# A change to a kernel

A Trainium2 kernel in raw Bass. Each change is traced through the code before it is run; then its result is given, and at the end why.

## The inputs

The reference program's inputs, by name, type and shape:

~~~text
x: float32 [8, 512, 256]
cond_256: float32 [8, 64]
L0_cond_attn_gamma_w: float32 [256, 64]
L0_cond_attn_beta_w: float32 [256, 64]
L0_cond_W_q: float32 [256, 256]
L0_cond_W_k: float32 [256, 256]
L0_cond_W_v: float32 [256, 256]
L0_cond_W_o: float32 [256, 256]
L0_cond_attn_alpha_w: float32 [256, 64]
L0_cond_ffn_gamma_w: float32 [256, 64]
L0_cond_ffn_beta_w: float32 [256, 64]
L0_cond_gate_w: float32 [1024, 256]
L0_cond_hidden_w: float32 [1024, 256]
L0_cond_out_w: float32 [256, 1024]
L0_cond_out_b: float32 [256]
L0_cond_ffn_alpha_w: float32 [256, 64]
L1_cond_weight: float32 [256]
L1_cond_bias: float32 [256]
L1_cond_lin_w: float32 [256, 64]
L1_cond_lin_b: float32 [256]
~~~

## The kernel

This version passes the check below. Parts that the changes do not touch are left out, as marked.

~~~python
from contextlib import ExitStack
import concourse.bass as bass
from concourse import mybir
F32 = mybir.dt.float32
F32R = mybir.dt.float32r
ALU = mybir.AluOpType
ACT = mybir.ActivationFunctionType
AX = mybir.AxisListType
P = 128
B = 8
T = 512
D = 256
KC = D // P
TT = T // P
NH = 16
DH = D // NH
HG = 4
NG = NH // HG
DT = 64
HID = 4 * D
JC = HID // P
EPS_RMS = 1e-6
EPS_LN = 1e-5
SCALE = (NH / D) ** 0.5
UNITS = NG * TT
NU = B * UNITS
DS = T * NH // 2 // P
HT = T // 2
PIECES = 12
PIECE_AT = 2
GH_AT = 28
LAG = 2
NE = 2 * B * JC
LAST = GH_AT + LAG + NE + 6
SCHEDULE = (("MT", 1, 0), ("TR", 1, 1), ("FT", 1, -2), ("Q", 0, 1), ("K", 0, 1), ("MT", 2, 0), ("WO", 0, -1),
            ("WO", 1, -1), ("MT", 3, 0), ("FT", 0, -1), ("V", 0, 1), ("Q", 1, 1), ("K", 1, 1), ("MT", 0, 1),
            ("V", 1, 1), ("TR", 0, 2))
PRO = [("COEF", 0, 0), ("TR", 0, 0), ("TR", 1, 0), ("Q", 0, 0), ("K", 0, 0), ("Q", 1, 0), ("K", 1, 0), ("V", 0, 0),
       ("V", 1, 0), ("TAB", 0, 0), ("MT", 0, 0), ("TR", 0, 1)]
def job_at(n):
    kind, i, d = SCHEDULE[n % UNITS]
    b = n // UNITS + d
    return (kind, i, b) if n >= 0 and 0 <= b < B else None
JOBS = PRO + [job_at(n) for n in range(LAST) if job_at(n)]
JOB_NO = {job: no + 1 for no, job in enumerate(JOBS)}
def f_evac_at(hf):
    return GH_AT + LAG + JC * (hf + 1)
SC = sorted([(f_evac_at(hf), 0, ("F", hf)) for hf in range(2 * B)]
            + [(n + 1, 1, job_at(n)) for n in range(LAST) if job_at(n) and job_at(n)[0] == "WO"])
SC_NO = {what: no + 1 for no, (_, _, what) in enumerate(SC)}
def build(nc, dram):
    with ExitStack() as ctx:
        def sb(name, shape, dt=F32):
            return ctx.enter_context(nc.sbuf_tensor(name, shape, dt))
        def ps(name, shape):
            return ctx.enter_context(nc.psum_tensor(name, shape, F32))
        def sem(name):
            return ctx.enter_context(nc.semaphore(name))
# ... lines 59 to 69 left out
        w2 = sb("w2", [P, D])
# ... lines 71 to 83 left out
        xr = sb("xr", [P, 2, TT, D])
# ... lines 85 to 90 left out
        sc = sb("sc", [P, 2, D])
# ... lines 92 to 95 left out
        act_y = sb("act_y", [P, 3, HT])
        a_hi = sb("a_hi", [P, 4, HT], F32R)
        a_lo = sb("a_lo", [P, 4, HT], F32R)
        tab_a = sb("tab_a", [P, 2, D])
        tab_b = sb("tab_b", [P, 2, D])
# ... lines 101 to 106 left out
        mv = sb("mv", [P, 2, 2])
        centre = sb("centre", [P, 2])
        rstd3 = sb("rstd3", [P, 2])
# ... lines 110 to 122 left out
        stack_d = nc.dram_tensor("stack_scratch", (2, 2, HG, P * T), F32, kind="Internal").ap()
        o_d = nc.dram_tensor("out_scratch", (2, 2, P, T), F32, kind="Internal").ap()
        tab_d = nc.dram_tensor("table_scratch", (4, B, D), F32, kind="Internal").ap()
        r_d = nc.dram_tensor("reciprocal_scratch", (2, P * DS), F32, kind="Internal").ap()
# ... lines 127 to 139 left out
        s_full = sem("s_full"); p_r = sem("p_r"); av_done = sem("av_done")
        o_r = sem("o_r"); o_w = sem("o_w"); den_in = sem("den_in"); oc_in = sem("oc_in")
        rec_r = sem("rec_r"); rec_w = sem("rec_w"); rec_in = sem("rec_in")
        omul_r = sem("omul_r"); ohi_r = sem("ohi_r"); olo_r = sem("olo_r")
        job_full = sem("job_full"); sc_r = sem("sc_r"); x_add = sem("x_add")
        xr_in = [[sem(f"xr_in{h}{u}") for u in range(2)] for h in range(2)]
        sq2 = sem("sq2"); rstd2_r = sem("rstd2_r"); fx_r = sem("fx_r"); bias_r = sem("bias_r")
        n2_hi_r = sem("n2_hi_r"); yf_r = sem("yf_r"); n2_lo_r = sem("n2_lo_r")
        gh_full = sem("gh_full"); t_r = sem("t_r"); s_r = sem("s_r"); y_r = sem("y_r")
        a_hi_r = sem("a_hi_r"); a_lo_r = sem("a_lo_r"); f_done = sem("f_done")
        stat_r = sem("stat_r"); mv_r = sem("mv_r"); centre_r = sem("centre_r"); rstd3_r = sem("rstd3_r")
        z_r = sem("z_r"); out_w = [[sem(f"out_w{h}{u}") for u in range(2)] for h in range(2)]
        def max_pair(mp):
            return (ps_m, ps_s)[mp % 2] if mp < 2 * JC else ps_m
        def gh_bank(e):
            if e < NU - GH_AT:
                return ps_g[:]
            return (ps_g[:], ps_s[:, 0], ps_m[:, 0])[e % 3]
        def gh_bank_user(e):
            if e < NU - GH_AT:
                return e - 1
            before = [d for d in range(e) if (0 if d < NU - GH_AT else d % 3) == e % 3]
            return before[-1] if before else None
        block = ctx.enter_context(nc.Block())
        @block.sync
        def _(sp):
            sp.dma_start(xa[:], dram["x"][0]).then_inc(xa_in, 16)
            sp.dma_start(cond[0:DT, :], dram["cond"]).then_inc(small_in, 16)
            for i, name in enumerate(("gamma1", "beta1", "gamma2", "beta2")):
                sp.dma_start(ada_w[0:DT, i, :], dram[name]).then_inc(small_in, 16)
            for i, name in ((4, "out_b"), (5, "l1_w"), (6, "l1_b")):
                sp.dma_start(tab_rows[:, i, :], dram[name].partition_broadcast(B)).then_inc(rows_in, 16)
            sp.dma_start(w2[:], dram["l1_w"].partition_broadcast(P)).then_inc(w2_in, 16)
            sp.wait_ge(consts, 5)
            for c in range(2):
# ... lines 175 to 189 left out
            def stack_read(b, g):
                c = g // 2
                for u in range(2):
                    sp.wait_ge(scr_w[u], 48 * (2 * b + c + 1))
                if b > 0:
                    sp.wait_ge(s_full, 2 * (UNITS * (b - 1) + TT * (g + 1)))
                for i, dst in enumerate((qs, ks)):
                    src = stack_d[i, c, 2 * (g % 2):2 * (g % 2) + 2].rearrange("j (r n) -> r j n", n=T)
                    sp.dma_start(dst[:, g].bitcast(F32), src).then_inc(stack_in[g], 16)
# ... lines 199 to 227 left out
            def rec_read(b, c):
# ... lines 229 to 231 left out
                sp.dma_start(d_c[:], r_d[c].rearrange("(h r n) -> h r n", r=1, n=T)
                             .broadcast_to([NH // 2, DH, T])).then_inc(rec_in, 16)
            def load_piece(w):
                if w >= 4:
                    sp.wait_ge(piece_lo, w - 3)
                if w < 8:
                    h, k, i = w // 4, w // 2 % 2, w % 2
                    src = dram[("gate", "hidden")[i]].rearrange("(k p) n -> k p n", p=P)[k][:, T * h:T * h + T]
                    dst = piece[:, w % 4]
                else:
                    src = dram["out_w"].rearrange("(m j p) n -> m p j n", j=2, p=P)[w - 8]
                    dst = piece[:, w % 4].rearrange("p (j n) -> p j n", j=2)
                sp.dma_start(dst, src).then_inc(piece_in[w % 4], 16)
            def load_xa(b):
                sp.wait_ge(xhat_r, TT * b)
                sp.dma_start(xa[:], dram["x"][b]).then_inc(xa_in, 16)
            def load_xr(b, h):
                if b < 2:
                    sp.wait_ge(piece_lo, PIECES)
                else:
                    sp.wait_ge(out_w[h][b % 2], 16 * (b // 2))
                sp.dma_start(xr[:, b % 2, 2 * h:2 * h + 2], dram["x"][b][:, 2 * h:2 * h + 2, :]).then_inc(xr_in[h][b % 2], 16)
            def load_tab_a(b):
                if b > 0:
                    sp.wait_ge(bias_r, 2 * b)
                sp.dma_start(tab_a[:], tab_d[0:2, b, :].partition_broadcast(P)).then_inc(tab_a_in, 16)
            def load_tab_b(b):
                if b > 0:
                    sp.wait_ge(z_r, 8 * b)
                sp.dma_start(tab_b[:], tab_d[2:4, b, :].partition_broadcast(P)).then_inc(tab_b_in, 16)
            def store(b, h):
                sp.wait_ge(z_r, 4 * (2 * b + h + 1))
                sp.dma_start(dram["out"][b][:, 2 * h:2 * h + 2, :], xr[:, b % 2, 2 * h:2 * h + 2]).then_inc(out_w[h][b % 2], 16)
            for c in range(2):
                for q in (2 * c, 2 * c + 1):
                    stack_write(0, q)
                for g in (2 * c, 2 * c + 1):
                    stack_read(0, g)
            max_rows(0, 0)
            sp.wait_ge(tab_p, 4)
            sp.wait_ge(tab_c, 4)
            sp.dma_start(tab_d.rearrange("k b n -> b k n"), tab_rows[:, 0:4]).then_inc(tab_w, 16)
            sp.wait_ge(tab_w, 16)
            for w in range(4):
                load_piece(w)
            load_xa(2)
            def unit(n):
                b, u = n // UNITS, n % UNITS
                def at(k, d):
                    return u == k and 0 <= b + d < B
                if PIECE_AT <= n < PIECE_AT + PIECES - 4:
                    load_piece(n - PIECE_AT + 4)
                if at(0, 0) and b > 0:
                    stack_read(b, 3)
                if at(0, -1):
                    o_write(b - 1, 3)
                if at(1, -1):
                    o_read(b - 1, 1)
                if at(1, 0):
                    max_rows(b, 1)
                if at(2, -3):
                    store(b - 3, 1)
                if at(2, -2):
                    load_tab_b(b - 2)
                if at(3, -1):
                    rec_write(b - 1, 1)
                    rec_read(b - 1, 1)
                    load_xr(b - 1, 1)
                if at(4, 1):
                    stack_write(b + 1, 0)
                if at(4, 0):
                    o_write(b, 0)
                if at(5, 1):
                    stack_write(b + 1, 1)
                if at(6, 0):
                    max_rows(b, 2)
                if at(6, 1):
                    stack_read(b + 1, 0)
                if at(8, 1):
                    stack_read(b + 1, 1)
                if at(8, 0):
                    o_write(b, 1)
                if at(9, 0):
                    o_read(b, 0)
                    max_rows(b, 3)
                if at(11, 0):
                    rec_write(b, 0)
                    rec_read(b, 0)
                if at(12, 1):
                    stack_write(b + 1, 2)
                if at(12, -2):
                    store(b - 2, 0)
                if at(12, 0):
                    o_write(b, 2)
                if at(13, 1):
                    stack_write(b + 1, 3)
                if at(13, 0):
                    load_xr(b, 0)
                if at(14, 1):
                    max_rows(b + 1, 0)
                    stack_read(b + 1, 2)
                if at(15, 3):
                    load_xa(b + 3)
                if at(15, 0):
                    load_tab_a(b)
            for n in range(LAST):
                unit(n)
            for h in range(2):
                for u in range(2):
                    sp.wait_ge(out_w[h][u], 16 * (B // 2))
        @block.gpsimd
        def _(pool):
            for i, name in ((4, "alpha1"), (5, "alpha2"), (6, "lin_w")):
                pool.dma_start(ada_w[0:DT, i, :], dram[name]).then_inc(table_w_in, 16)
            pool.dma_start(ada_w[DT:DT + 1, 6, :], dram["lin_b"].rearrange("(a n) -> a n", a=1)).then_inc(table_w_in, 16)
# ... lines 347 to 353 left out
            roots = [0]
            def root(out, var, eps, made):
                roots[0] += 1
                pool.tensor_scalar(out, var, eps, None, ALU.add).then_inc(eps_r, 1)
                pool.wait_ge(eps_r, roots[0])
                pool.tensor_tensor(out, out, minus_half[:, 0:out.shape[1]], ALU.pow).then_inc(made, 1)
            def root1(b):
                pool.wait_ge(sq1, TT * (b + 1))
                if b > 1:
                    pool.wait_ge(xhat_r, TT * (b - 1))
                root(rstd1[:, b % 2], ss1[:, b % 2], EPS_RMS, rstd1_r)
# ... lines 365 to 370 left out
            def v_copy(b, g):
                pool.wait_ge(v_st_r, 2 * (b + 1))
                if b > 0:
                    pool.wait_ge(av_done, UNITS * (b - 1) + TT * (g + 1))
                pool.tensor_copy(v[:, g, :, :, 0:DH], v_st[:, :, g * HG * DH:(g + 1) * HG * DH]
                                 .rearrange("p t (i d) -> p t i d", d=DH)).then_inc(v_c, 1)
            def piece_low(w):
                pool.wait_ge(piece_hi, w + 1)
                if w < 8:
                    h, k, i = w // 4, w // 2 % 2, w % 2
                    hi, lo = gh_hi[:, k, i, T * h:T * h + T], gh_lo[:, k, i, T * h:T * h + T]
                else:
                    rows = slice(2 * (w - 8), 2 * (w - 8) + 2)
                    hi, lo = (a[:, rows].rearrange("p j n -> p (j n)") for a in (ow_hi, ow_lo))
                pool.tensor_tensor(lo, piece[:, w % 4], hi.bitcast(F32), ALU.subtract).then_inc(piece_lo, 1)
            def a_low(e):
                pool.wait_ge(a_hi_r, e + 1)
                if e >= 4:
                    pool.wait_ge(f_done, e - 3)
                pool.tensor_tensor(a_lo[:, e % 4, :], act_y[:, e % 3, :], a_hi[:, e % 4, :].bitcast(F32), ALU.subtract)\
                    .then_inc(a_lo_r, 1)
            def o_norm(b, c):
                k = 2 * b + c
                pool.wait_ge(oc_in, 16 * (k + 1))
                pool.wait_ge(rec_in, 16 * (k + 1))
                pool.tensor_tensor(o_c[:], o_c[:], d_c[:], ALU.mult).then_inc(omul_r, 1)
            def o_low(b, c):
                pool.wait_ge(ohi_r, 2 * b + c + 1)
                pool.tensor_tensor(on_lo[:, c, :], o_c[:], on_hi[:, c, :].bitcast(F32), ALU.subtract).then_inc(olo_r, 1)
            def add_to_x(what):
                b, h = (what[1] // 2, what[1] % 2) if what[0] == "F" else (what[2], what[1])
                pool.wait_ge(sc_r, SC_NO[what])
                if what[0] == "WO":
                    pool.wait_ge(xr_in[h][b % 2], 16 * (b // 2 + 1))
                else:
                    pool.wait_ge(bias_r, 2 * b + h + 1)
                xs = xr[:, b % 2, 2 * h:2 * h + 2]
                pool.tensor_tensor(xs, xs, sc[:], ALU.add).then_inc(x_add, 1)
            def norm2(b, h):
                hf = 2 * b + h
                pool.wait_ge(sq2, 2 * (hf + 1))
                root(rstd2[:, h], ss2[:, h], EPS_RMS, rstd2_r)
                pool.wait_ge(rstd2_r, hf + 1)
                if hf > 0:
                    pool.wait_ge(n2_lo_r, 2 * hf)
                for t in range(2):
                    pool.tensor_scalar(fx[:, t, :], xr[:, b % 2, 2 * h + t], rstd2[:, h, t:t + 1], None, ALU.mult)\
                        .then_inc(fx_r, 1)
            def add_bias(b, h):
                hf = 2 * b + h
                pool.wait_ge(fx_r, 2 * (hf + 1))
                pool.wait_ge(tab_a_in, 16 * (b + 1))
                xs = xr[:, b % 2, 2 * h:2 * h + 2]
                pool.tensor_tensor(xs, xs, tab_a[:, 1:2, :].broadcast_to([P, 2, D]), ALU.add).then_inc(bias_r, 1)
            def n2_low(b, h):
                hf = 2 * b + h
                for k in range(KC):
                    pool.wait_ge(yf_r, 2 * hf + k + 1)
                    pool.tensor_tensor(n2_lo[:, h, k, :], y_f[:, k, :], n2_hi[:, h, k, :].bitcast(F32), ALU.subtract)\
                        .then_inc(n2_lo_r, 1)
            def moments(b, h):
                hf = 2 * b + h
                pool.wait_ge(mv_r, 2 * (hf + 1))
                pool.tensor_scalar(centre[:], mv[:, :, 0], -1.0, None, ALU.mult).then_inc(centre_r, 1)
                root(rstd3[:], mv[:, :, 1], EPS_LN, rstd3_r)
            def normalise(b, h):
                hf = 2 * b + h
                pool.wait_ge(centre_r, hf + 1)
                pool.wait_ge(rstd3_r, hf + 1)
                for t in range(2):
                    xs = xr[:, b % 2, 2 * h + t]
                    pool.tensor_scalar(xs, xs, centre[:, t:t + 1], rstd3[:, t:t + 1], ALU.add, ALU.mult).then_inc(z_r, 1)
            def weigh(b, h):
                hf = 2 * b + h
                if hf == 0:
                    pool.wait_ge(w2_r, 1)
                pool.wait_ge(z_r, 4 * hf + 2)
                xs = xr[:, b % 2, 2 * h:2 * h + 2]
                pool.tensor_tensor(xs, xs, w2[:].unsqueeze(1).broadcast_to([P, 2, D]), ALU.mult).then_inc(z_r, 1)
                pool.wait_ge(z_r, 4 * hf + 3)
                pool.wait_ge(tab_b_in, 16 * (b + 1))
                pool.tensor_tensor(xs, xs, tab_b[:, 1:2, :].broadcast_to([P, 2, D]), ALU.add).then_inc(z_r, 1)
            root1(0)
            pool.memset(v[:, :, :, :, DH:32], 1.0).then_inc(consts, 1)
# ... lines 455 to 459 left out
            pool.wait_ge(w2_in, 16)
            pool.tensor_tensor(w2[:], w2[:], w2[:], ALU.mult).then_inc(w2_r, 1)
            pool.wait_ge(rows_in, 48)
            pool.wait_ge(tab_c, 4)
            pool.tensor_tensor(tab_rows[:, 1], tab_rows[:, 1], tab_rows[:, 4], ALU.mult).then_inc(tab_p, 1)
            for m, (row, op) in enumerate(((6, ALU.add), (5, ALU.mult), (6, ALU.add))):
                pool.tensor_tensor(tab_rows[:, 3], tab_rows[:, 3], tab_rows[:, row], op).then_inc(tab_p, 1)
                pool.wait_ge(tab_p, m + 2)
            def unit(n):
                b, u = n // UNITS, n % UNITS
                e = n - GH_AT - 1
                def at(k, d):
                    return u == k and 0 <= b + d < B
                if at(0, -3):
                    moments(b - 3, 1)
                    normalise(b - 3, 1)
                if at(1, -3):
                    weigh(b - 3, 1)
                if at(4, -1):
                    o_norm(b - 1, 1)
                if at(9, -1):
                    norm2(b - 1, 0)
                if at(10, -2):
                    moments(b - 2, 0)
                    normalise(b - 2, 0)
                if at(10, 2):
                    root1(b + 2)
                if at(12, -1):
                    norm2(b - 1, 1)
                if at(13, 0):
                    o_norm(b, 0)
                if 0 <= e < NE:
                    a_low(e)
                if PIECE_AT <= n < PIECE_AT + PIECES:
                    piece_low(n - PIECE_AT)
                if at(0, 1):
                    n_low(b + 1, 0)
                if at(1, 0) and b > 0:
                    v_copy(b, 3)
                if at(2, 1):
                    n_low(b + 1, 1)
                if at(3, -2):
                    n2_low(b - 2, 1)
                if at(5, -1):
                    o_low(b - 1, 1)
                if at(6, -2):
                    add_to_x(("F", 2 * (b - 2)))
                if at(7, -1):
                    add_to_x(("WO", 0, b - 1))
                if at(8, -1):
                    add_to_x(("WO", 1, b - 1))
                if at(9, -1):
                    add_bias(b - 1, 0)
                if at(10, -1):
                    n2_low(b - 1, 0)
                if at(11, -2):
                    weigh(b - 2, 0)
                if at(13, -1):
                    add_bias(b - 1, 1)
                if at(14, 0):
                    o_low(b, 0)
                if at(14, -2):
                    add_to_x(("F", 2 * (b - 2) + 1))
                if at(15, 1):
                    for g in range(NG - 1):
                        v_copy(b + 1, g)
            for n in range(LAST):
                unit(n)
        @block.scalar
        def _(act):
            for i, (name, arrived) in enumerate((("wq", wqk_in), ("wk", wqk_in), ("wv", wvo_in), ("wo", wvo_in))):
                act.dma_start(w_raw[:, :, i, :], dram[name].rearrange("(k p) n -> p k n", p=P)).then_inc(arrived, 16)
            squared = [0]
            def square(x, out, made):
                squared[0] += 1
                if squared[0] > 1:
                    act.wait_ge(sq1, sum_sq[0])
                    act.wait_ge(sq2, sum_sq[1])
                act.activation(junk[:], x, ACT.Square, scale=1.0 / DH, accum_out=out).then_inc(made, 1)
                sum_sq[0 if made is sq1 else 1] += 1
            sum_sq = [0, 0]
# ... lines 541 to 546 left out
            def square2(b, h, t):
                if t == 0:
                    act.wait_ge(x_add, SC_NO["WO", h, b])
                    if b > 0:
                        act.wait_ge(rstd2_r, 2 * (b - 1) + h + 1)
                square(xr[:, b % 2, 2 * h + t], ss2[:, h, t:t + 1], sq2)
            def norm1(b, t):
# ... lines 554 to 556 left out
                act.activation(nx[:, :, t, :], xa[:, t, :].rearrange("p (k n) -> p k n", k=KC), ACT.Copy,
                               scale=rstd1[:, b % 2, t:t + 1]).then_inc(xhat_r, 1)
            def y_copy(b, k, bank):
                act.wait_ge(job_full, JOB_NO["TR", k, b])
                act.activation(n_hi[:, k, :], bank, ACT.Identity, scale=coef[:, 0, k, b:b + 1], bias=coef[:, 1, k, b:b + 1])\
                    .then_inc(n_hi_r, 1)
# ... lines 563 to 570 left out
            def v_evac(b, w, bank):
                act.wait_ge(job_full, JOB_NO["V", w, b])
                if b > 0:
                    act.wait_ge(v_c, NG * b)
                act.activation(v_st[:, 2 * w:2 * w + 2].rearrange("p t n -> p (t n)"), bank, ACT.Copy).then_inc(v_st_r, 1)
# ... lines 576 to 592 left out
            def exps(n, h):
                act.wait_ge(s_full, 2 * n + h + 1)
                if n == 0 and h == 0:
                    act.wait_ge(w_lo_r, 3)
                if n == 1 and h == 0:
                    act.wait_ge(job_full, JOB_NO["TAB", 0, 0])
                if n > 1 and h == 0:
                    act.wait_ge(av_done, n - 1)
                act.activation(prob[:, n % 2, 2 * h:2 * h + 2, :], ps_s[:], ACT.Exp, scale=SCALE).then_inc(p_r, 1)
            def o_evac(b, g):
                n = NG * b + g
                act.wait_ge(av_done, TT * (n + 1))
                if n > 0:
                    act.wait_ge(o_w, 16 * n)
                act.activation(o_raw[:], ps_o[:], ACT.Copy).then_inc(o_r, 1)
            def o_high(b, c):
                act.wait_ge(omul_r, 2 * b + c + 1)
                if b > 0:
                    act.wait_ge(job_full, JOB_NO["WO", 1, b - 1])
                act.activation(on_hi[:, c, :], o_c[:], ACT.Copy).then_inc(ohi_r, 1)
            def tanh(e):
                act.wait_ge(gh_full, e + 1)
                if e >= 2:
                    act.wait_ge(y_r, e - 1)
                act.activation(gate_t[:, e % 2, :], gh_bank(e)[:, 0:HT], ACT.Tanh, scale=0.5).then_inc(t_r, 1)
            def a_high(e):
                act.wait_ge(y_r, e + 1)
                if e >= 4:
                    act.wait_ge(f_done, e - 3)
                act.activation(a_hi[:, e % 4, :], act_y[:, e % 3, :], ACT.Copy).then_inc(a_hi_r, 1)
            def piece_high(w):
                act.wait_ge(piece_in[w % 4], 16 * (w // 4 + 1))
                if w < 8:
                    h, k, i = w // 4, w // 2 % 2, w % 2
                    hi = gh_hi[:, k, i, T * h:T * h + T]
                else:
                    hi = ow_hi[:, 2 * (w - 8):2 * (w - 8) + 2].rearrange("p j n -> p (j n)")
                act.activation(hi, piece[:, w % 4], ACT.Copy).then_inc(piece_hi, 1)
            def evac(job):
                kind, i, b = job
                if kind == "TR":
                    y_copy(b, i, ps_j[:])
                elif kind in "QK":
                    qk_high(b, 2 * i + "QK".index(kind), ps_j[:])
                elif kind == "V":
                    v_evac(b, i, ps_j[:])
                elif kind == "MT":
                    max_high(b, i)
                elif kind == "FT":
                    yf_copy(b, i)
# ... lines 643 to 663 left out
            act.activation(tab_rows[:, 1], ps_g[0:B, D:2 * D], ACT.Copy).then_inc(tab_c, 1)
            act.activation(tab_rows[:, 2], ps_g[0:B, D:2 * D], ACT.Copy, scale=0.5).then_inc(tab_c, 1)
            act.activation(tab_rows[:, 3], ps_o[0:B, 0:D], ACT.Tanh).then_inc(tab_c, 1)
            for t in range(TT):
                norm1(1, t)
            max_high(0, 0)
            act.wait_ge(pad_written, 64)
            def unit(n):
                b, u = n // UNITS, n % UNITS
                e = n - GH_AT
                def at(k, d):
                    return u == k and 0 <= b + d < B
                if n < NU:
                    exps(n, 0)
                if u == 0 and 0 < n <= NU:
                    o_evac(b - 1, 3)
                elif u % TT == 0 and 0 < n < NU:
                    o_evac(b, u // TT - 1)
                if 0 <= e - 1 < NE:
                    a_high(e - 1)
                if n == 0:
                    evac(("TR", 0, 1))
                elif job_at(n - 1):
                    evac(job_at(n - 1))
                if at(5, -1):
                    o_high(b - 1, 1)
                if at(14, 0):
                    o_high(b, 0)
                if n < NU:
                    exps(n, 1)
                if 0 <= e < NE:
                    tanh(e)
                if PIECE_AT <= n < PIECE_AT + PIECES:
                    piece_high(n - PIECE_AT)
                if 4 <= u < 8 and 0 <= b + 2 < B:
                    square1(b + 2, u - 4)
                if 11 <= u < 15 and 0 <= b + 2 < B:
                    norm1(b + 2, u - 11)
                if at(8, -1):
                    square2(b - 1, 0, 0)
                    square2(b - 1, 0, 1)
                if at(9, -1):
                    square2(b - 1, 1, 0)
                if at(10, -1):
                    square2(b - 1, 1, 1)
# ... lines 709 to 711 left out
        def _(dve):
            def w_low(n, low, high, src):
                dve.wait_ge(w_hi_r, n)
                dve.tensor_tensor(low, src, high.bitcast(F32), ALU.subtract).then_inc(w_lo_r, 1)
            def qk_low(b, q, bank):
                u = q % 2
                dve.wait_ge(qk_hi_r, 4 * b + q + 1)
                dve.tensor_tensor(qk_lo[:, u, :], bank, qk_hi[:, u, :].bitcast(F32), ALU.subtract).then_inc(qk_lo_r, 1)
            def max_low(b, g):
                n = NG * b + g
                dve.wait_ge(m_hi_r, n + 1)
                dve.scalar_tensor_tensor(out=m_hl[:, 1, :], in0=ps_j[0:2 * HG * 2, 0:P], scalar=-1.0,
                                         in1=m_hl[:, 0, :].bitcast(F32), op0=ALU.mult, op1=ALU.subtract)\
                   .then_inc(m_lo_r, 1)
            def reduce_max(mp):
                n, h = mp // 2, mp % 2
                group, qt = n // TT, n % TT
                dve.wait_ge(mx_full, mp + 1)
                if qt == 0 and h == 0 and group >= 2:
                    dve.wait_ge(job_full, JOB_NO["MT", (group - 2) % NG, (group - 2) // NG])
                dve.tensor_reduce(mx[:, group % 2, :, h, qt], max_pair(mp)[:], AX.X, ALU.max).then_inc(mx_red, 1)
            def scale(what):
                no = SC_NO[what]
                if no > 1:
                    dve.wait_ge(x_add, no - 1)
                if what[0] == "F":
                    hf = what[1]
                    dve.wait_ge(f_done, JC * (hf + 1))
                    dve.wait_ge(tab_b_in, 16 * (hf // 2 + 1))
                    dve.tensor_tensor(sc[:], ps_f[:], tab_b[:, 0:1, :].broadcast_to([P, 2, D]), ALU.mult).then_inc(sc_r, 1)
                else:
                    dve.wait_ge(job_full, JOB_NO[what])
                    dve.wait_ge(tab_a_in, 16 * (what[2] + 1))
                    dve.tensor_tensor(sc[:], ps_j[:].rearrange("p (t n) -> p t n", t=2),
                                      tab_a[:, 0:1, :].broadcast_to([P, 2, D]), ALU.mult).then_inc(sc_r, 1)
            def o_recip(b, c):
                dve.wait_ge(den_in, 16 * (2 * b + c + 1))
                dve.reciprocal(d_s[:], d_s[:]).then_inc(rec_r, 1)
            def statistics(b, h):
                hf = 2 * b + h
                dve.wait_ge(x_add, SC_NO["F", hf])
                if hf > 0:
                    dve.wait_ge(rstd3_r, hf)
                for t in range(2):
                    dve.bn_stats(st[:, t, :], xr[:, b % 2, 2 * h + t]).then_inc(stat_r, 1)
                for t in range(2):
                    dve.wait_ge(stat_r, 2 * hf + t + 1)
                    dve.bn_aggr(mv[:, t, :], st[:, t, :]).then_inc(mv_r, 1)
            def gate(e):
                bank = gh_bank(e)
                dve.wait_ge(t_r, e + 1)
                dve.scalar_tensor_tensor(out=gate_t[:, e % 2, :], in0=gate_t[:, e % 2, :], scalar=1.0, in1=bank[:, 0:HT],
                                         op0=ALU.add, op1=ALU.mult).then_inc(s_r, 1)
                dve.wait_ge(s_r, e + 1)
                if e >= 3:
                    dve.wait_ge(a_lo_r, e - 2)
                dve.tensor_tensor(act_y[:, e % 3, :], bank[:, HT:T], gate_t[:, e % 2, :], ALU.mult).then_inc(y_r, 1)
            dve.wait_ge(rstd1_r, 1)
            for t in range(TT):
                dve.tensor_scalar(nx[:, :, t, :], xa[:, t, :].rearrange("p (k n) -> p k n", k=KC), rstd1[:, 0, t:t + 1],
                                  None, ALU.mult).then_inc(xhat_r, 1)
            w_low(1, w_lo[:, :, 0:2], w_hi[:, :, 0:2], w_raw[:, :, 0:2])
            w_low(2, w_lo[:, :, 2], w_hi[:, :, 2], w_raw[:, :, 2])
            w_low(3, wo_lo[:], wo_hi[:], w_raw[:, :, 3])
            for q, bank in enumerate((ps_s[:, 0], ps_s[:, 1], ps_m[:, 0], ps_m[:, 1])):
                qk_low(0, q, bank)
            for mp in range(2 * JC):
                reduce_max(mp)
                if mp == 10:
                    max_low(0, 0)
            def unit(n):
                b, u = n // UNITS, n % UNITS
                e = n - GH_AT
                def at(k, d):
                    return u == k and 0 <= b + d < B
                if n + JC < NU:
                    reduce_max(2 * (n + JC))
                if at(6, -2):
                    scale(("F", 2 * (b - 2)))
                if at(14, -2):
                    scale(("F", 2 * (b - 2) + 1))
                job = job_at(n - 1)
                if job and job[0] in "QK":
                    qk_low(job[2], 2 * job[1] + "QK".index(job[0]), ps_j[:])
                elif job and job[0] == "MT":
                    max_low(job[2], job[1])
                elif job and job[0] == "WO":
                    scale(job)
                if at(2, -1):
                    o_recip(b - 1, 1)
                if at(11, 0):
                    o_recip(b, 0)
                if at(9, -2):
                    statistics(b - 2, 0)
                if at(15, -2):
                    statistics(b - 2, 1)
                if n + JC < NU:
                    reduce_max(2 * (n + JC) + 1)
                if 0 <= e < NE:
                    gate(e)
            for n in range(LAST):
                unit(n)
        @block.tensor
        def _(pe):
            W, WO, N, O = (w_hi, w_lo), (wo_hi, wo_lo), (n_hi, n_lo), (on_hi, on_lo)
            GH, N2, OW, A = (gh_hi, gh_lo), (n2_hi, n2_lo), (ow_hi, ow_lo), (a_hi, a_lo)
            PARTS = ((0, 0), (1, 0), (0, 1))
            def job_evacuated(job):
                kind, i, b = job
                if kind == "TR":
                    pe.wait_ge(yn_r, 2 * b + i + 1)
                elif kind in "QK":
# ... lines 824 to 828 left out
                elif kind == "WO":
                    pe.wait_ge(sc_r, SC_NO[job])
                elif kind == "FT":
                    pe.wait_ge(yf_r, 2 * (2 * b + i + 1))
            def split_product(out, lhs, rhs):
                steps = [(a, c, k) for k in range(KC) for a, c in PARTS]
                for n, (a, c, k) in enumerate(steps):
                    mm = pe.matmul(out, lhs(a, k), rhs(c, k), start=(n == 0), stop=(n == len(steps) - 1))
                return mm
            def transposes(b, k, bank):
                pe.wait_ge(xhat_r, TT * (b + 1))
                for t in range(TT):
                    mm = pe.transpose(bank[:, t * P:(t + 1) * P], nx[:, k, t, :], ident[:])
                mm.then_inc(job_full, 1)
            def project_qk(b, q, bank):
                i, c = q % 2, q // 2
# ... lines 845 to 847 left out
            def project_v(b, w, bank):
                pe.wait_ge(n_lo_r, 2 * (b + 1))
                for t in (2 * w, 2 * w + 1):
                    mm = split_product(bank[:, D * (t % 2):D * (t % 2 + 1)],
                                       lambda a, k: N[a][:, k, t * P:(t + 1) * P], lambda a, k: W[a][:, k, 2, :])
                mm.then_inc(job_full, 1)
            def project_o(b, w):
                pe.wait_ge(olo_r, 2 * (b + 1))
                for t in (2 * w, 2 * w + 1):
                    mm = split_product(ps_j[:, D * (t % 2):D * (t % 2 + 1)],
                                       lambda a, k: O[a][:, k, t * P:(t + 1) * P], lambda a, k: WO[a][:, k, :])
                mm.then_inc(job_full, 1)
            def max_transpose(b, g):
                pe.wait_ge(mx_red, 2 * TT * (NG * b + g + 1))
                pe.transpose(ps_j[0:2 * HG * 2, 0:P], mx[:, g % 2].rearrange("p s j t -> p (s j t)"), ident[:])\
                  .then_inc(job_full, 1)
            def ffn_transposes(b, h):
                pe.wait_ge(fx_r, 2 * (2 * b + h + 1))
                for k in range(KC):
                    for t in range(2):
                        mm = pe.transpose(ps_j[:, k * HT + t * P:k * HT + (t + 1) * P], fx[:, t, k * P:(k + 1) * P], ident[:])
                mm.then_inc(job_full, 1)
            def max_scores(mp):
                n, j = mp // 2, mp % 2
                b, g, qt = n // UNITS, n // TT % NG, n % TT
                if qt == 0 and j == 0:
                    pe.wait_ge(stack_in[g], 32 * (b + 1))
                if mp == 0:
                    pe.wait_ge(qk_lo_r, 4)
                elif 2 <= mp < 2 * JC:
                    pe.wait_ge(mx_red, mp - 1)
                elif mp >= 2 * JC:
                    pe.wait_ge(mx_red, mp)
                for s in range(2):
                    r = 64 * s
                    mm = pe.matmul(max_pair(mp)[:, s, :], qs[r:r + 64, g, j, qt * P:(qt + 1) * P], ks[r:r + 64, g, j, :],
                                   start=True, stop=True)
                mm.then_inc(mx_full, 1)
            def scores(n, j):
                b, g, kb = n // UNITS, n // TT % NG, n % TT
                if kb == 0 and j == 0:
                    pe.wait_ge(m_in, 64 * (NG * b + g + 1))
                if n + j == 0:
                    pe.wait_ge(mx_red, 2 * JC)
                else:
                    pe.wait_ge(p_r, 2 * n + j)
                for s in range(2):
                    r = 64 * s
                    mm = pe.matmul(ps_s[:, s, :], ks[r:r + 64, g, j, kb * P:(kb + 1) * P], qs[r:r + 64, g, j, :],
                                   start=True, stop=True)
                mm.then_inc(s_full, 1)
            def attend(n):
                group, g, kb = n // TT, n // TT % NG, n % TT
                pe.wait_ge(p_r, 2 * (n + 1))
                if kb == 0:
                    pe.wait_ge(v_c, group + 1)
                    if group > 0:
                        pe.wait_ge(o_r, group)
                for i in range(HG):
                    mm = pe.matmul(ps_o[32 * i:32 * i + 32, :], v[:, g, kb, i, :], prob[:, n % 2, i, :],
                                   start=(kb == 0), stop=(kb == TT - 1), skip_group_check=True)
                mm.then_inc(av_done, 1)
            def gate_hidden(e, steps):
                hf, j, bank = e // JC, e % JC, gh_bank(e)
                if steps[0] == 0:
                    user = gh_bank_user(e)
                    if user is not None:
                        pe.wait_ge(y_r, user + 1)
                    if e >= NU - GH_AT:
                        pe.wait_ge(p_r, 2 * NU)
                        pe.wait_ge(mx_red, 2 * NU)
                    if j == 0:
                        pe.wait_ge(n2_lo_r, 2 * (hf + 1))
                    if e == 0:
                        pe.wait_ge(piece_lo, PIECES)
                for m in steps:
                    i, k, (a, c) = m // 6, m // 3 % 2, PARTS[m % 3]
                    mm = pe.matmul(bank[:, HT * i:HT * (i + 1)], GH[a][:, k, i, j * P:(j + 1) * P], N2[c][:, hf % 2, k, :],
                                   start=(m % 6 == 0), stop=(m % 6 == 5), skip_group_check=True)
                if steps[-1] == 11:
                    mm.then_inc(gh_full, 1)
            def project_out(e):
                hf, j = e // JC, e % JC
                pe.wait_ge(a_lo_r, e + 1)
                if j == 0 and hf > 0:
                    pe.wait_ge(sc_r, SC_NO["F", hf - 1])
                for t in range(2):
                    for m, (a, c) in enumerate(PARTS):
                        mm = pe.matmul(ps_f[:, t, :], A[a][:, e % 4, t * P:(t + 1) * P], OW[c][:, j, :],
                                       start=(j == 0 and m == 0 and t == 0), stop=(j == JC - 1 and m == 2),
                                       skip_group_check=True)
                mm.then_inc(f_done, 1)
            def run(job):
                kind, i, b = job
                if kind == "TR":
# ... lines 943 to 954 left out
            for i in range(4):
                for k in range(KC):
                    n = KC * i + k
                    mm = pe.matmul(ps_o[:, n * B:(n + 1) * B], ada_w[0:DT, i, k * P:(k + 1) * P], cond[0:DT, :],
                                   start=(n == 0), stop=True, skip_group_check=True)
            mm.then_inc(job_full, 1)
            pe.wait_ge(consts, 6)
            transposes(0, 0, ps_j)
# ... lines 963 to 973 left out
            for k in range(3):
                rows = DT + (k == 2)
                mm = pe.matmul(ps_g[0:B, D * k:D * (k + 1)] if k < 2 else ps_o[0:B, 0:D], cond[0:rows, :],
                               ada_w[0:rows, 4 + k, :], start=(k != 1), stop=True, skip_group_check=True)
            mm.then_inc(job_full, 1)
            for mp in range(2 * JC):
                max_scores(mp)
                if mp == 10:
                    job_evacuated(("V", 1, 0))
                    max_transpose(0, 0)
            job_evacuated(("MT", 0, 0))
            transposes(1, 0, ps_j)
            pe.wait_ge(tab_c, 4)
            pe.wait_ge(consts, 7)
            job_evacuated(("V", 0, 0))
            last = [("TR", 0, 1)]
            def unit(n):
                e = n - GH_AT
                for h in range(2):
                    if n < NU:
                        scores(n, h)
                    if n + JC < NU:
                        max_scores(2 * (n + JC) + h)
                    if h == 0 and 0 < n <= NU:
                        attend(n - 1)
                    if 0 <= e < NE:
                        gate_hidden(e, range(8) if h == 0 else range(8, 12))
                if 0 <= e - LAG < NE:
                    project_out(e - LAG)
                job = job_at(n)
                if job:
                    job_evacuated(last[0])
                    run(job)
                    last[0] = job
            for n in range(LAST):
                unit(n)
_TRANSPOSED = {
# ... lines 1011 to 1015 left out
_PLAIN = {"lin_b": "L1_cond_lin_b", "l1_w": "L1_cond_weight", "l1_b": "L1_cond_bias", "out_b": "L0_cond_out_b"}
def kernel(**inputs):
# ... lines 1018 to 1026 left out
    dram = {k[3:]: nc.dram_tensor(k, a.shape, mybir.dt.from_np(a.dtype), kind="ExternalInput").ap()
            for k, a in arrays.items()}
    dram["out"] = nc.dram_tensor("out_y", (B, P, TT, D), F32, kind="ExternalOutput").ap()
# ... lines 1030 to 1033 left out
~~~

## The check

Each version is built for the chip and then run in the instruction-level simulator with its race detector on. The run must end, and the outputs must be finite and agree with the reference within bounds. A version can fail by a data race, a semaphore race, a deadlock, NaN or inf, wrong values, a read of memory that it has not written, or a refusal by the build. The simulator fills memory that was never written with NaN and refuses most reads of bytes that still belong to an earlier tile.

## Change 1, to the kernel above

~~~diff
--- before.py
+++ after.py
@@ -31,6 +31,7 @@
 GH_AT = 28
 LAG = 2
 NE = 2 * B * JC
+TAIL = NU - GH_AT
 LAST = GH_AT + LAG + NE + 6
 SCHEDULE = (("MT", 1, 0), ("TR", 1, 1), ("FT", 1, -2), ("Q", 0, 1), ("K", 0, 1), ("MT", 2, 0), ("WO", 0, -1),
             ("WO", 1, -1), ("MT", 3, 0), ("FT", 0, -1), ("V", 0, 1), ("Q", 1, 1), ("K", 1, 1), ("MT", 0, 1),
@@ -146,19 +147,19 @@
         sq2 = sem("sq2"); rstd2_r = sem("rstd2_r"); fx_r = sem("fx_r"); bias_r = sem("bias_r")
         n2_hi_r = sem("n2_hi_r"); yf_r = sem("yf_r"); n2_lo_r = sem("n2_lo_r")
         gh_full = sem("gh_full"); t_r = sem("t_r"); s_r = sem("s_r"); y_r = sem("y_r")
-        a_hi_r = sem("a_hi_r"); a_lo_r = sem("a_lo_r"); f_done = sem("f_done")
+        a_hi_r = sem("a_hi_r"); a_lo_r = sem("a_lo_r"); a_tail_r = sem("a_tail_r"); f_done = sem("f_done")
         stat_r = sem("stat_r"); mv_r = sem("mv_r"); centre_r = sem("centre_r"); rstd3_r = sem("rstd3_r")
         z_r = sem("z_r"); out_w = [[sem(f"out_w{h}{u}") for u in range(2)] for h in range(2)]
         def max_pair(mp):
             return (ps_m, ps_s)[mp % 2] if mp < 2 * JC else ps_m
         def gh_bank(e):
-            if e < NU - GH_AT:
+            if e < TAIL:
                 return ps_g[:]
             return (ps_g[:], ps_s[:, 0], ps_m[:, 0])[e % 3]
         def gh_bank_user(e):
-            if e < NU - GH_AT:
+            if e < TAIL:
                 return e - 1
-            before = [d for d in range(e) if (0 if d < NU - GH_AT else d % 3) == e % 3]
+            before = [d for d in range(e) if (0 if d < TAIL else d % 3) == e % 3]
             return before[-1] if before else None
         block = ctx.enter_context(nc.Block())
         @block.sync
@@ -279,8 +280,6 @@
                 b, u = n // UNITS, n % UNITS
                 def at(k, d):
                     return u == k and 0 <= b + d < B
-                if PIECE_AT <= n < PIECE_AT + PIECES - 4:
-                    load_piece(n - PIECE_AT + 4)
                 if at(0, 0) and b > 0:
                     stack_read(b, 3)
                 if at(0, -1):
@@ -334,6 +333,8 @@
                     load_xa(b + 3)
                 if at(15, 0):
                     load_tab_a(b)
+                if PIECE_AT <= n - 1 < PIECE_AT + PIECES - 4:
+                    load_piece(n - 1 - PIECE_AT + 4)
             for n in range(LAST):
                 unit(n)
             for h in range(2):
@@ -470,10 +471,10 @@
                 e = n - GH_AT - 1
                 def at(k, d):
                     return u == k and 0 <= b + d < B
-                if at(0, -3):
+                if at(0, -3) and b - 3 < B - 1:
                     moments(b - 3, 1)
                     normalise(b - 3, 1)
-                if at(1, -3):
+                if at(1, -3) and b - 3 < B - 1:
                     weigh(b - 3, 1)
                 if at(4, -1):
                     o_norm(b - 1, 1)
@@ -488,7 +489,7 @@
                     norm2(b - 1, 1)
                 if at(13, 0):
                     o_norm(b, 0)
-                if 0 <= e < NE:
+                if 0 <= e < TAIL:
                     a_low(e)
                 if PIECE_AT <= n < PIECE_AT + PIECES:
                     piece_low(n - PIECE_AT)
@@ -518,13 +519,15 @@
                     add_bias(b - 1, 1)
                 if at(14, 0):
                     o_low(b, 0)
-                if at(14, -2):
+                if at(14, -2) and n < LAST - JC:
                     add_to_x(("F", 2 * (b - 2) + 1))
                 if at(15, 1):
                     for g in range(NG - 1):
                         v_copy(b + 1, g)
             for n in range(LAST):
                 unit(n)
+            pool.wait_ge(mv_r, 4 * B)
+            root(rstd3[:], mv[:, :, 1], EPS_LN, rstd3_r)
         @block.scalar
         def _(act):
             for i, (name, arrived) in enumerate((("wq", wqk_in), ("wk", wqk_in), ("wv", wvo_in), ("wo", wvo_in))):
@@ -673,26 +676,27 @@
                 e = n - GH_AT
                 def at(k, d):
                     return u == k and 0 <= b + d < B
+                job = ("TR", 0, 1) if n == 0 else job_at(n - 1)
+                if job and job[0] in ("Q", "K", "V", "MT"):
+                    evac(job)
                 if n < NU:
                     exps(n, 0)
+                if 0 <= e - 1 < NE:
+                    a_high(e - 1)
+                if n < NU:
+                    exps(n, 1)
                 if u == 0 and 0 < n <= NU:
                     o_evac(b - 1, 3)
                 elif u % TT == 0 and 0 < n < NU:
                     o_evac(b, u // TT - 1)
-                if 0 <= e - 1 < NE:
-                    a_high(e - 1)
-                if n == 0:
-                    evac(("TR", 0, 1))
-                elif job_at(n - 1):
-                    evac(job_at(n - 1))
+                if job and job[0] in ("TR", "FT"):
+                    evac(job)
+                if 0 <= e < NE:
+                    tanh(e)
                 if at(5, -1):
                     o_high(b - 1, 1)
                 if at(14, 0):
                     o_high(b, 0)
-                if n < NU:
-                    exps(n, 1)
-                if 0 <= e < NE:
-                    tanh(e)
                 if PIECE_AT <= n < PIECE_AT + PIECES:
                     piece_high(n - PIECE_AT)
                 if 4 <= u < 8 and 0 <= b + 2 < B:
@@ -763,9 +767,35 @@
                 dve.scalar_tensor_tensor(out=gate_t[:, e % 2, :], in0=gate_t[:, e % 2, :], scalar=1.0, in1=bank[:, 0:HT],
                                          op0=ALU.add, op1=ALU.mult).then_inc(s_r, 1)
                 dve.wait_ge(s_r, e + 1)
-                if e >= 3:
+                if 3 <= e < TAIL + 3:
                     dve.wait_ge(a_lo_r, e - 2)
+                elif e >= TAIL + 3:
+                    dve.wait_ge(a_tail_r, e - 2 - TAIL)
                 dve.tensor_tensor(act_y[:, e % 3, :], bank[:, HT:T], gate_t[:, e % 2, :], ALU.mult).then_inc(y_r, 1)
+            def a_low(e):
+                dve.wait_ge(a_hi_r, e + 1)
+                if e - 4 >= TAIL:
+                    dve.wait_ge(f_done, e - 3)
+                else:
+                    dve.wait_ge(f_done, TAIL)
+                dve.tensor_tensor(a_lo[:, e % 4, :], act_y[:, e % 3, :], a_hi[:, e % 4, :].bitcast(F32), ALU.subtract)\
+                   .then_inc(a_tail_r, 1)
+            def last_norm():
+                hf = 2 * B - 1
+                dve.wait_ge(sc_r, SC_NO["F", hf])
+                dve.wait_ge(bias_r, hf + 1)
+                xs = xr[:, hf // 2 % 2, 2:4]
+                dve.tensor_tensor(xs, xs, sc[:], ALU.add).then_inc(x_add, 1)
+                statistics(B - 1, 1)
+                dve.wait_ge(mv_r, 2 * (hf + 1))
+                for t in range(2):
+                    dve.scalar_tensor_tensor(out=xs[:, t], in0=xs[:, t], scalar=mv[:, t, 0:1], in1=w2[:],
+                                             op0=ALU.subtract, op1=ALU.mult).then_inc(z_r, 1)
+                dve.wait_ge(rstd3_r, hf + 1)
+                for t in range(2):
+                    dve.wait_ge(z_r, 4 * hf + t + 1)
+                    dve.scalar_tensor_tensor(out=xs[:, t], in0=xs[:, t], scalar=rstd3[:, t:t + 1], in1=tab_b[:, 1],
+                                             op0=ALU.mult, op1=ALU.add).then_inc(z_r, 1)
             dve.wait_ge(rstd1_r, 1)
             for t in range(TT):
                 dve.tensor_scalar(nx[:, :, t, :], xa[:, t, :].rearrange("p (k n) -> p k n", k=KC), rstd1[:, 0, t:t + 1],
@@ -786,10 +816,6 @@
                     return u == k and 0 <= b + d < B
                 if n + JC < NU:
                     reduce_max(2 * (n + JC))
-                if at(6, -2):
-                    scale(("F", 2 * (b - 2)))
-                if at(14, -2):
-                    scale(("F", 2 * (b - 2) + 1))
                 job = job_at(n - 1)
                 if job and job[0] in "QK":
                     qk_low(job[2], 2 * job[1] + "QK".index(job[0]), ps_j[:])
@@ -797,20 +823,27 @@
                     max_low(job[2], job[1])
                 elif job and job[0] == "WO":
                     scale(job)
+                if n + JC < NU:
+                    reduce_max(2 * (n + JC) + 1)
+                if at(6, -2):
+                    scale(("F", 2 * (b - 2)))
+                if at(14, -2):
+                    scale(("F", 2 * (b - 2) + 1))
                 if at(2, -1):
                     o_recip(b - 1, 1)
                 if at(11, 0):
                     o_recip(b, 0)
                 if at(9, -2):
                     statistics(b - 2, 0)
-                if at(15, -2):
+                if at(15, -2) and b - 2 < B - 1:
                     statistics(b - 2, 1)
-                if n + JC < NU:
-                    reduce_max(2 * (n + JC) + 1)
+                if TAIL <= e - 1 < NE:
+                    a_low(e - 1)
                 if 0 <= e < NE:
                     gate(e)
             for n in range(LAST):
                 unit(n)
+            last_norm()
         @block.tensor
         def _(pe):
             W, WO, N, O = (w_hi, w_lo), (wo_hi, wo_lo), (n_hi, n_lo), (on_hi, on_lo)
@@ -907,28 +940,29 @@
                     mm = pe.matmul(ps_o[32 * i:32 * i + 32, :], v[:, g, kb, i, :], prob[:, n % 2, i, :],
                                    start=(kb == 0), stop=(kb == TT - 1), skip_group_check=True)
                 mm.then_inc(av_done, 1)
-            def gate_hidden(e, steps):
+            def gate_hidden(e):
                 hf, j, bank = e // JC, e % JC, gh_bank(e)
-                if steps[0] == 0:
-                    user = gh_bank_user(e)
-                    if user is not None:
-                        pe.wait_ge(y_r, user + 1)
-                    if e >= NU - GH_AT:
-                        pe.wait_ge(p_r, 2 * NU)
-                        pe.wait_ge(mx_red, 2 * NU)
-                    if j == 0:
-                        pe.wait_ge(n2_lo_r, 2 * (hf + 1))
-                    if e == 0:
-                        pe.wait_ge(piece_lo, PIECES)
-                for m in steps:
+                user = gh_bank_user(e)
+                if user is not None:
+                    pe.wait_ge(y_r, user + 1)
+                if e >= TAIL:
+                    pe.wait_ge(p_r, 2 * NU)
+                    pe.wait_ge(mx_red, 2 * NU)
+                if j == 0:
+                    pe.wait_ge(n2_lo_r, 2 * (hf + 1))
+                if e == 0:
+                    pe.wait_ge(piece_lo, PIECES)
+                for m in range(12):
                     i, k, (a, c) = m // 6, m // 3 % 2, PARTS[m % 3]
                     mm = pe.matmul(bank[:, HT * i:HT * (i + 1)], GH[a][:, k, i, j * P:(j + 1) * P], N2[c][:, hf % 2, k, :],
                                    start=(m % 6 == 0), stop=(m % 6 == 5), skip_group_check=True)
-                if steps[-1] == 11:
-                    mm.then_inc(gh_full, 1)
+                mm.then_inc(gh_full, 1)
             def project_out(e):
                 hf, j = e // JC, e % JC
-                pe.wait_ge(a_lo_r, e + 1)
+                if e < TAIL:
+                    pe.wait_ge(a_lo_r, e + 1)
+                else:
+                    pe.wait_ge(a_tail_r, e - TAIL + 1)
                 if j == 0 and hf > 0:
                     pe.wait_ge(sc_r, SC_NO["F", hf - 1])
                 for t in range(2):
@@ -989,15 +1023,18 @@
             last = [("TR", 0, 1)]
             def unit(n):
                 e = n - GH_AT
-                for h in range(2):
-                    if n < NU:
-                        scores(n, h)
-                    if n + JC < NU:
-                        max_scores(2 * (n + JC) + h)
-                    if h == 0 and 0 < n <= NU:
-                        attend(n - 1)
-                    if 0 <= e < NE:
-                        gate_hidden(e, range(8) if h == 0 else range(8, 12))
+                if n + JC < NU:
+                    max_scores(2 * (n + JC))
+                if n < NU:
+                    scores(n, 0)
+                if 0 < n <= NU:
+                    attend(n - 1)
+                if n < NU:
+                    scores(n, 1)
+                if n + JC < NU:
+                    max_scores(2 * (n + JC) + 1)
+                if 0 <= e < NE:
+                    gate_hidden(e)
                 if 0 <= e - LAG < NE:
                     project_out(e - LAG)
                 job = job_at(n)
~~~

### Trace

1. Hunks in order. (a) `TAIL = NU - GH_AT` is 100; NU=128, NE=128, LAST=164. (b) New semaphore `a_tail_r`; bank helpers are renamed only. (c) SP: `load_piece` moves one unit later, to the unit's end. (d) Pool: `moments`, `normalise`, `weigh` of half 15 go, `a_low` stops at e=99, the add of F 15 goes, and a final `root(rstd3...)` is added. (e) Act: evacuations, `exps`, `o_evac` and `tanh` are reordered. (f) DVE: `a_low` for e≥100 and `last_norm` (on `xr`, `mv`, `w2`, `tab_b`, `x_add`, `z_r`); scales move behind the second `reduce_max`. (g) PE: `gate_hidden` is unsplit, `project_out` waits on `a_tail_r` from e=100, and unit order changes.

2. SP pieces. `load_piece(w)` now runs at n=w-1 and waits `piece_lo >= w-3`, which `piece_low(w-4)` gives at Pool unit w-2. First trip: n=3, w=4, piece_lo 1. Last: n=10, w=11, piece_lo 8. `piece_high(w)` comes at unit w+2. No cycle.

3. PE order. Does `max_scores(2*(n+JC))` ahead of `scores(n,0)` hold up its own supply? It waits `stack_in[g]` when n+8 starts a group. For (b+1,0) that is u=8; SP reads at u=6 and wants `s_full` only for batch b-1's group 0 shifted by one batch, that is scores through u=3 of batch b. For (b+1,2) it is u=0 of the next batch; the read at u=14 wants scores through u=11. For (b,3), needed at u=4, the read at u=0 wants the previous batch's scores. Each required score is issued in an earlier PE unit. The bodies of `max_rows` and `stack_write` are left out; the printed waits close without a loop.

4. Act order. In unit n, Q/K/V/MT evacuation serves a job PE ran in unit n-1, so it does not need unit n's scores. `exps(n,1)` waits `s_full` from `scores(n,1)`, which waits `p_r >= 2n+1`, given by `exps(n,0)` just before. `o_evac` follows and waits `av_done` from `attend(n-1)`, issued ahead of `scores(n,1)`. `attend` of the next group's first block waits `o_r` one PE unit later. TR and FT evacuation precede PE's `job_evacuated`, which stands at the end of unit n. Closed.

5. DVE order. `scale(("F", hf))` at u=6 or 14 now follows `reduce_max(2*(n+JC)+1)`. PE issues that max before `project_out` in the same unit, so its wait on `sc_r` for F hf-1 is still reachable. WO scales fall at u=7 and 8 and F at 6 and 14, so SC's order stands.

6. The split `a_low`. Pool gives `a_lo_r` 100 in all. DVE unit 129 runs `a_low(100)`: `a_hi_r >= 101`, `f_done >= 100`. `project_out(99)` is in PE unit 129 after `gate_hidden(101)`, whose bank is `ps_m[:, 0]` with no previous user, so `gate(101)`, later on DVE, is not needed. For e=104 the wait is `f_done >= 101`, freeing slot 0 from e=100. For e=127 it is `f_done >= 124`.
   `gate(102)` waits `a_lo_r >= 100`; `gate(103)` waits `a_tail_r >= 1`, the completion of `a_low(100)`; `gate(127)` waits 25, which is `a_low(124)`. `project_out(127)` waits `a_tail_r >= 28`. Slots and counts agree.

7. `last_norm` values. It forms (x-mean)·w2, then ·rstd3 + `tab_b[:, 1]`, the same product as before in another order. `tab_b` arrived under the wait in `scale`. `w2` was squared by Pool in the prologue; later Pool semaphores reach DVE. `x_add` gets its last increment from DVE, but `scale(("F", 15))` first waited for all earlier ones (`dve.wait_ge(x_add, no - 1)`), so that handover of producer is ordered.

8. Is the handover of `z_r` ordered as well? Pool increments it to 60: for half 14, `normalise(7,0)` at n=154 makes 57 and 58, `weigh(7,0)` at n=155 makes 59 and 60. DVE's first pair in `last_norm` should be 61 and 62.
   Before that pair DVE waits `sc_r` (its own), `bias_r >= 16` (Pool n=141), `x_add` (Pool's last at n=150, then its own), `rstd3_r >= 15` inside `statistics`, and `mv_r >= 32` (its own).
   `rstd3_r` 15 comes from `moments(7,0)`, before `normalise(7,0)` and `weigh(7,0)` on Pool. It says nothing of increments 57 to 60.

9. Does some longer path order them? `f_done` 128 comes through `a_tail_r`, which DVE, Act and PE make among themselves in the tail; Pool's `a_low` ended at n=128. PE's last `n2_lo_r` need is Pool n=147. SP's `store(7,0)` waits `z_r >= 60` and signals only `out_w`, which DVE never reads. `rstd3_r >= 16`, after Pool's final `root`, does stand behind `weigh`, but DVE waits for it only after the first pair is issued. No printed line closes this.

10. Effect. Pool waits `z_r >= 58` and `>= 59` in `weigh(7,0)`, and SP waits `z_r >= 60` before storing half 14. With Pool at 58 and DVE's pair landed the count is 60, and the store could start before `weigh`. The Trainium skill's overview page says engines run in parallel and meet only through semaphores, so being several units earlier in the program does not order Pool before DVE. In ordinary timing Pool would finish first: half 14's statistics come at DVE unit 153 and `last_norm` after 163, so values probably stay right, but different increments can meet these waits. `store(7,1)`'s wait for 64 needs every increment and is safe.

11. The remaining place: Pool's last `root(rstd3...)` waits `mv_r >= 32`, the exact total; `rstd3`'s earlier reader, `normalise(7,0)`, is covered by `weigh`'s wait on `z_r` only if that wait is sound. The same gap touches it.

12. Weighing: counts, slots, banks and the reordered queues close with no cycle. One fault stands: `z_r` takes increments from Pool and DVE with no order between 57–60 and DVE's first pair, while Pool and SP wait at 58, 59 and 60. The forecast is that the detector reports a semaphore race on `z_r`; the doubt is whether it judges by possible order or by the order that occurred.

Verdict before the run: it fails with a semaphore race (chance of passing: 30 in 100).

### Result

The version failed with a semaphore race.

~~~text
SemaphoreRace: DVE (I-6088) increments semaphore 185:z_r from 60 to 61 and is not ordered after Pool (I-2145)'s wait for it >= 58, which can be met by Pool (I-2142) (incremented it to 57), Pool (I-2143) (incremented it to 58) and also by Pool (I-2142) (incremented it to 57) and this update: on hardware the wait may pass after either.
~~~

## Trying a fix

Step 8 found this: `weigh(7,0)`'s wait for 58 is the Pool wait, and the first `z_r` increment of `last_norm`, 60 to 61, is the DVE update. The repair must make DVE observe all 60 Pool increments before that pair, which also covers the waits for 59 and 60.

~~~diff
--- before.py
+++ after.py
@@ -789,4 +789,5 @@
                 statistics(B - 1, 1)
                 dve.wait_ge(mv_r, 2 * (hf + 1))
+                dve.wait_ge(z_r, 4 * hf)
                 for t in range(2):
                     dve.scalar_tensor_tensor(out=xs[:, t], in0=xs[:, t], scalar=mv[:, t, 0:1], in1=w2[:],
~~~

With `hf` 15 the wait is for 60, exactly Pool's total, so 61 to 64 follow every counted increment and Pool's own waits. `weigh(7,0)` needs nothing from `last_norm`, so no cycle appears. The final `root` on Pool still needs only `mv_r` 32. The `x_add` handover is already ordered. The remaining risk is a race in the reordered queues or the `a_tail_r` split, hidden until now or resting on left-out lines. Chance of passing: 87 in 100.

The patched version passed the check.

The run bears out the race's cause, and the patch cures it; it was not run on a chip. Given up is any overlap of `last_norm`'s first pair with the end of half 14's Pool work. "The repair must make DVE observe all 60" is too strong: a semaphore of DVE's own would also serve, if `store(7,1)` waited on it. "Needs only `mv_r` 32" is false: `root` also has `pool.wait_ge(eps_r, roots[0])`.

## Why change 1 failed

An increment that a wait for at least a count did not count is safe when it is ordered after the wait, or after the increments that the wait counted. Ordered after neither, it may stand in for one of them, whatever the count was in the run.

Before the change Pool alone incremented `z_r`, in its own queue order, and that protected these waits.

Chip: the unpatched waits permit `weigh` to start before the second `normalise` result lands, or half 14 to be stored before it is weighed. DVE reaches `last_norm` some units later in its program, so whether timing ever brings this about is not run.

The trace in hindsight. The forecast was right. Steps 8 and 9 decided it, and both hold: no printed path ordered Pool's last four increments before DVE's first pair. Step 10's case of 58 and a DVE pair making 60 holds too.

Step 12's doubt is settled: the detector judged by possible order, since it objected although the count already stood at 60. Step 11's dependent gap on `rstd3` is closed in the patched version, where DVE's increments come after Pool's 60 and `weigh`'s wait is sound. Steps 3 and 4 rested partly on left-out bodies (`max_rows`, `stack_write`, part of `job_evacuated`).

To carry over. When a change moves some of a counted semaphore's increments to another engine, check each increment against every wait that does not count it but that it could help to meet in place of a counted one: it must be ordered after that wait, or after the increments that the wait counts, not only after some earlier event of the old producer.
